# A change to a kernel

A Trainium2 kernel in raw Bass. Each change is traced through the code before it is run; then its result is given, and at the end why.

## The inputs

The reference program's inputs, by name, type and shape:

~~~text
L0_attn_x: float32 [4, 1024, 128]
L0_attn_norm_w: float32 [128]
L0_attn_in_proj_w: float32 [512, 128]
L0_attn_conv_w: float32 [256, 4]
L0_attn_conv_b: float32 [256]
L0_attn_x_proj_w: float32 [48, 256]
L0_attn_dt_proj_w: float32 [256, 16]
L0_attn_dt_proj_b: float32 [256]
L0_attn_A_log: float32 [256, 16]
L0_attn_D: float32 [256]
L0_attn_out_proj_w: float32 [128, 256]
L0_attn_norm_f_w: float32 [128]
L0_ffn_W1: float32 [8, 128, 512]
L0_ffn_b1: float32 [8, 512]
L0_ffn_W2: float32 [8, 512, 128]
L0_ffn_b2: float32 [8, 128]
L0_ffn_gate_W: float32 [128, 8]
L0_ffn_shared_W: float32 [128, 128]
L0_ffn_shared_b: float32 [128]
L0_ffn_gamma: float32 [128]
L0_ffn_beta: float32 [128]
L1_attn_Wq: float32 [16, 128, 8]
L1_attn_bq: float32 [16, 8]
L1_attn_Wk: float32 [16, 128, 8]
L1_attn_bk: float32 [16, 8]
L1_attn_Wv: float32 [16, 128, 8]
L1_attn_bv: float32 [16, 8]
L1_attn_Wo: float32 [128, 128]
L1_attn_bo: float32 [128]
L1_ffn_router_w: float32 [128, 64]
L1_ffn_w1: float32 [64, 128, 128]
L1_ffn_w2: float32 [64, 64, 128]
~~~

## The kernel

This version passes the check below. Parts that the changes do not touch are left out, as marked.

~~~python
from contextlib import ExitStack
import numpy as np
import concourse.bass as bass
from concourse import mybir
F32 = mybir.dt.float32
F32R = mybir.dt.float32r
BF16 = mybir.dt.bfloat16
I32 = mybir.dt.int32
U32 = mybir.dt.uint32
ALU = mybir.AluOpType
ACT = mybir.ActivationFunctionType
AX = mybir.AxisListType
# ... lines 13 to 16 left out
CH = 512
# ... lines 18 to 20 left out
def chunk(tile, i, n=CH):
    return tile[:, bass.ds(i * n, n)]
# ... lines 23 to 30 left out
def past(i, n=2):
    return not (isinstance(i, int) and i < n)
D_IN = 256
NST = 16
RANK = 16
TAPS = 4
RING = 4
# ... lines 38 to 43 left out
def filled(keep, done):
    return 16 * sum(s is done for _, s in zero_fills(keep))
def mamba_front(nc, io, keep):
    XN, U, DT, G, XT = keep["XN"], keep["U"], keep["DT"], keep["G"], keep["XT"]
    with ExitStack() as ctx:
        sb = lambda n, s, d=F32: ctx.enter_context(nc.sbuf_tensor("a_" + n, s, d))
        sem = lambda n: ctx.enter_context(nc.semaphore(n))
        bank = lambda n: ctx.enter_context(nc.psum_tensor(n, [P, CH], F32))
# ... lines 52 to 160 left out
        def _(act):
            nc.scalar.preload_act_table_set(LN_EXP)
            act.wait_ge(s_zero, 4)
            def square(i, k):
                if past(i):
                    act.wait_ge(s_ms, i - 1)
                nc.scalar.activation(SQ[:, k, :], chunk(XT, i), ACT.Square).then_inc(s_sq, 1)
            def inverse(i, k):
                act.wait_ge(s_ms, i + 1)
                if past(i):
# ... lines 171 to 174 left out
            def branch(b, h):
                for c in range(2):
                    act.wait_ge(s_xps, b * 4 + h * 2 + c + 1)
                    nc.scalar.activation(XB[:, c, bass.ds(b * pad + TAPS - 1 + h * CH, CH)], ps_x[c][:],
                                         ACT.Copy).then_inc(s_xb, 1)
# ... lines 180 to 194 left out
            nc.scalar.activation(dt_full[:].rearrange("p c n -> p (c n)"), ps_bc[0][:], ACT.Copy).then_inc(s_wc, 1)
# ... lines 196 to 202 left out
            def exps(i, k):
                act.wait_ge(s_bcps, i + 1)
                nc.scalar.activation(chunk(G, i), ps_bc[k][:], ACT.Copy).then_inc(s_hi, 1)
                for c in range(2):
                    act.wait_ge(s_dtps, i * 2 + c + 1)
                    if past(i):
# ... lines 209 to 213 left out
                for c in range(2):
                    act.wait_ge(s_e, i * 2 + c + 1)
                    if past(i):
# ... lines 217 to 220 left out
        def _(dve):
# ... lines 222 to 224 left out
            def normed(i, k):
                dve.wait_ge(s_r, i + 1)
                nc.vector.scalar_tensor_tensor(out=chunk(XN, i), in0=chunk(XT, i), scalar=norm_w[:, 0:1],
# ... lines 228 to 241 left out
                                                                 in1=out, op0=ALU.mult, op1=ALU.add)
                        ins.then_inc(s_cv if k == TAPS - 1 else s_tap, 1)
            dve.wait_ge(s_x[0], 16)
            normed(0, 0)
            normed(1, 1)
            dve.wait_ge(s_zero, 4 + 2 * BATCH)
            for b in range(1, BATCH):
                dve.wait_ge(s_x[b], 16)
                for h in range(2):
                    normed(b * 2 + h, h)
                    conv(b - 1, h)
            for h in range(2):
                conv(BATCH - 1, h)
            def add_ln(i, k):
                for c in range(2):
                    dve.wait_ge(s_l, i * 2 + c + 1)
                    dve.wait_ge(s_t2, i * 2 + c + 1)
                    nc.vector.tensor_tensor(chunk2(DT, c, i), chunk2(DT, c, i), L[:, k, c, :], ALU.add).then_inc(s_c, 1)
            def softplus(i, k):
                dve.wait_ge(s_hi, i + 1)
                nc.vector.scalar_tensor_tensor(out=chunk(G, i), in0=chunk(G, i).bitcast(F32), scalar=low[:, 0:1],
                                               in1=ps_bc[k][:], op0=ALU.mult, op1=ALU.add).then_inc(s_g, 1)
                for c in range(2):
                    dve.wait_ge(s_abs, i * 2 + c + 1)
                    nc.vector.tensor_scalar(chunk2(DT, c, i), ps_dt[k][c][:], dt_b[:, c:c + 1], 0.0,
                                            ALU.add, ALU.max).then_inc(s_rel, 1)
                for c in range(2):
                    dve.wait_ge(s_e, i * 2 + c + 1)
                    if past(i):
                        dve.wait_ge(s_t2, i * 2 + c - 3)
                    nc.vector.tensor_scalar(W[:, k, c, :], E[:, k, c, :], 1.0, -1.0, ALU.add, ALU.add).then_inc(s_t, 1)
                if past(i, 1):
                    add_ln(i - 1, 1 - k)
            dve.wait_ge(s_low, 4)
            twos(dve, NCH, softplus)
            add_ln(NCH - 1, 1)
        @block.tensor
        def _(pe):
            pe.wait_ge(s_zero, 3)
            def mean_square(i, k):
                pe.wait_ge(s_sq, i + 1)
                if past(i):
                    pe.wait_ge(s_lnr, i - 1)
                nc.tensor.matmul(ps_rms[k][:], ones[:], SQ[:, k, :], start=True, stop=True).then_inc(s_ms, 1)
            def x_branch(i):
                pe.wait_ge(s_xn, i + 1)
                for c in range(2):
                    if past(i, 1):
                        pe.wait_ge(s_xb, i * 2 + c - 1)
                    nc.tensor.matmul(ps_x[c][:], in_w[:, c * P:(c + 1) * P], chunk(XN, i),
                                     start=True, stop=True).then_inc(s_xps, 1)
            mean_square(0, 0)
            mean_square(1, 1)
            pe.wait_ge(s_w, 16 * 7)
            x_branch(0)
            with pe.Fori(1, NCH // 2) as j:
                for k in range(2):
                    mean_square(j * 2 + k, k)
                    x_branch(j * 2 + k - 1)
            x_branch(NCH - 1)
            for c in range(2):
                mm = nc.tensor.matmul(ps_bc[0][:, c * D_IN:(c + 1) * D_IN], xp_dt[:, c * P:(c + 1) * P], dt_w[:], start=True, stop=True)
            mm.then_inc(s_wp, 1)
            pe.wait_ge(s_wc, 1)
            pe.wait_ge(s_xp, 16 * 4)
            pe.wait_ge(s_xb, 2 * NCH)
            def x_proj(i, k):
                pe.wait_ge(s_u, i * 2 + 2)
                if past(i):
                    pe.wait_ge(s_g, i - 1)
                for c in range(2):
                    mm = nc.tensor.matmul(ps_bc[k][:], xp_bc[:, c, :], chunk2(U, c, i), start=c == 0, stop=c == 1)
                mm.then_inc(s_bcps, 1)
                for c in range(2):
                    if past(i):
                        pe.wait_ge(s_rel, i * 2 + c - 3)
                    for d in range(2):
                        mm = nc.tensor.matmul(ps_dt[k][c][:], dt_full[:, d, c * P:(c + 1) * P], chunk2(U, d, i), start=d == 0, stop=d == 1)
                    mm.then_inc(s_dtps, 1)
            twos(pe, NCH, x_proj)
# ... lines 322 to 329 stand in the diff
        sem = lambda n: ctx.enter_context(nc.semaphore(n))
        bank = lambda n: ctx.enter_context(nc.psum_tensor(n, [P, CH], F32))
        sel = sb("sel", [P, 2 * NST, P], F32R)
        ident, selw = keep["ident"], keep["selw"]
        A = sb("A", [P, 2, NST])
        Dw = sb("D", [P, 2])
        DU = sb("DU", [P, 2, 2, CH])
        dA = sb("dA", [P, 2, 2, CH])
        H = sb("H", [P, RING, 2, CH])
        B_sb = keep["X1"][:, RING * CH:(RING + 2) * CH].rearrange("p (k n) -> p k n", n=CH)
        inp = keep["X1"][:, (RING + 2) * CH:(RING + 4) * CH].rearrange("p (k n) -> p k n", n=CH)
        HC = sb("HC", [P, RING, 2, CH])
        diag = sb("diag", [P, 2, P])
        C_sb = keep["X1"][:, 0:RING * CH].rearrange("p (k n) -> p k n", n=CH)
        last = sb("last", [P, 2, NST])
        ps_in = [ctx.enter_context(nc.psum_tensor(f"ps_in{k}", [P, 2, CH], F32)) for k in range(2)]
        ps_b = [ps_in[k][:, 1, :] for k in range(2)]
        ps_c, ps_m = bank("ps_c"), bank("ps_m")
        ps_y = [bank(f"ps_y{c}") for c in range(2)]
        s_w = sem("s_weights")
        s_sel = sem("s_sel")
        s_a = sem("s_A")
        s_b = sem("s_b_spread")
        s_c = sem("s_c_spread")
        s_da = sem("s_decay")
        s_cs = sem("s_c_copied")
        s_du = sem("s_dt_u")
        s_in = sem("s_input")
        s_h = sem("s_state")
        s_hl = sem("s_state_saved")
        s_hc = sem("s_c_times_state")
        s_y = sem("s_y_added")
        s_out = sem("s_y_out")
        s_own = sem("s_own_step")
        s_zt = sem("s_zero_rows")
        zero = keep["X1"][:, T:T + ZERO]
        s_m, s_mc, s_mi = sem("s_b_spread_early"), sem("s_b_copied"), sem("s_input_by_pool")
        keep["used"] += [s_w, s_sel, s_a, s_b, s_c, s_da, s_cs, s_du, s_in, s_h, s_hl, s_hc, s_y, s_out, s_own, s_m, s_mc, s_mi, s_zt]
        ctx.enter_context(nc.allow_non_contiguous_dma(reason="small per-feature vectors"))
        block = ctx.enter_context(nc.Block())
        @block.sync
        def _(sp):
            sp.dma_start(A[:], io["A_log"].rearrange("(c p) n -> p c n", p=P)).then_inc(s_w, 16)
            sp.dma_start(Dw[:], io["D"].rearrange("(c p) -> p c", p=P)).then_inc(s_w, 16)
            for dst, src in zip(keep["back_w"], (io["in_wT"][:, D_IN:2 * D_IN], io["out_wT"].rearrange("(c p) n -> p c n", p=P),
                                                 io["norm_f_w"].rearrange("(p a) -> p a", a=1))):
                sp.dma_start(dst[:], src).then_inc(keep["s_kw"], 16)
            sp.wait_ge(s_zt, 1)
            for rows, done in zero_fills(keep):
                n, width = rows.shape
                sp.dma_start(rows.rearrange("(p a) n -> p (a n)", p=P), zero[:, 0:n // P * width]).then_inc(done, 16)
        @block.gpsimd
        def _(pool):
            nc.gpsimd.memset(zero, 0.0).then_inc(s_zt, 1)
            def times_c(i, g):
                pool.wait_ge(s_cs, i * N + g + 1)
                pool.wait_ge(s_h, i * 2 * N + 2 * g + 2)
                if past(i, 1) or g >= RING:
# ... lines 388 to 402 stand in the diff
                for h in range(2):
                    chunk_of(b, h)
        @block.scalar
        def _(act):
            nc.scalar.preload_act_table_set(LN_EXP)
            act.wait_ge(s_w, 32)
            nc.scalar.activation(A[:], A[:], ACT.Exp).then_inc(s_a, 1)
            act.wait_ge(s_a, 2)
            def save(g):
                nc.scalar.activation(last[:, :, g], H[:, g % RING, :, CH - 1], ACT.Copy).then_inc(s_hl, 1)
            def y_out(i):
                for c in (1, 0):
# ... lines 415 to 431 stand in the diff
                            save(g - 2)
                        elif h == 1 and g < 2:
                            save(N - 2 + g)
                        else:
                            act.sem_inc(s_own, 1)
                    for c in (1, 0):
                        out = (ps_in[k][:] if g in BY_POOL else dA[:, k])[:, c, :]
                        nc.scalar.activation(out, chunk2(DT, c, i), ACT.Exp,
                                             scale=A[:, c, g:g + 1]).then_inc(s_da, 1)
                    act.wait_ge(s_c, i * N + g + 1)
# ... lines 442 to 449 stand in the diff
            chunk_of(0, 1)
            with act.Fori(1, BATCH) as b:
                for h in range(2):
                    chunk_of(b, h)
            y_out(NCH - 1)
        @block.vector
        def _(dve):
            for q in range(4):
                nc.vector.tensor_copy(sel[:, :, q * 32:(q + 1) * 32], selw[:]).then_inc(s_sel, 1)
            dve.wait_ge(s_a, 1)
            nc.vector.tensor_scalar(A[:], A[:], -1.0, None, ALU.mult).then_inc(s_a, 1)
            dve.wait_ge(s_w, 32)
            for c in range(2):
                nc.vector.tensor_scalar(diag[:, c, :], ident[:], Dw[:, c:c + 1], None, ALU.mult).then_inc(s_sel, 1)
            def chunk_of(b, h):
                i = b * 2 + h
                both = lambda a: a[:, :, bass.ds(i * CH, CH)]
                nc.vector.tensor_tensor(DU[:, h], both(DT), both(U), ALU.mult).then_inc(s_du, 1)
                def input_of(g):
                    k = g % 2
                    dve.wait_ge(s_b, i * ND + by_dve(g) + 1)
                    if g == 0:
                        dve.wait_ge(s_du, i + 1)
                    if past(i, 1) or g >= 2:
                        dve.wait_ge(s_h, i * 2 * N + 2 * (g - 1))
                    nc.vector.tensor_tensor(ps_in[k][:], DU[:, h], row_wide(ps_b[k], 2), ALU.mult).then_inc(s_in, 1)
                def state(g, c):
                    k = g % 2
                    n = i * 2 * N + 2 * g
                    decay, new = dA[:, k], ps_in[k][:]
                    if g in BY_POOL:
# ... lines 481 to 487 stand in the diff
                            dve.wait_ge(s_hl, b * N + g - RING + 1)
                        elif h == 1 and g < RING:
                            dve.wait_ge(s_hl, b * N + N - RING + 1 + g)
                    dve.wait_ge(s_da, n + 2 - c)
                    if past(i, 1) or g >= RING:
                        dve.wait_ge(s_hc, n + 2 - c - 2 * RING)
                    nc.vector.tensor_tensor_scan(H[:, g % RING, c, :], decay[:, c, :], new[:, c, :],
                                                 last[:, c, g:g + 1] if h else 0.0, ALU.mult, ALU.add).then_inc(s_h, 1)
                input_of(0)
                for g in range(N):
                    state(g, 1)
                    if g + 1 < N and g + 1 not in BY_POOL:
                        input_of(g + 1)
                    state(g, 0)
            chunk_of(0, 0)
            chunk_of(0, 1)
            with dve.Fori(1, BATCH) as b:
                for h in range(2):
                    chunk_of(b, h)
        @block.tensor
        def _(pe):
            pe.wait_ge(s_sel, 6)
            def spread(i, g):
                k = g % 2
                if past(i, 1) or g >= 2:
                    pe.wait_ge(s_h, i * 2 * N + 2 * (g - 2) + 1)
                if g not in BY_POOL:
                    nc.tensor.matmul(ps_b[k], sel[:, g, :], chunk(G, i), start=True, stop=True).then_inc(s_b, 1)
# ... lines 516 to 525 stand in the diff
                        nc.tensor.matmul(ps_y[c][:], diag[:, c, :], chunk2(U, c, i), start=False, stop=False, skip_group_check=True)
                for c in (1, 0):
                    pe.wait_ge(s_hc, i * 2 * N + 2 * g + 2 - c)
                    if g == 0 and past(i, 1):
                        pe.wait_ge(s_out, i * 2 - c)
                    nc.tensor.matmul(ps_y[c][:], ident[:], HC[:, g % RING, c, :], start=g == 0, stop=g == N - 1,
                                     skip_group_check=True).then_inc(s_y, 1)
            def chunk_of(i, last):
                for g in range(N):
                    if g + 2 < N:
# ... lines 536 to 551 stand in the diff
                chunk_of(i, False)
            chunk_of(NCH - 1, True)
            add(NCH - 1, N - 1)
def mamba_back(nc, io, keep):
    XN, U, XT, X1 = keep["XN"], keep["U"], keep["XT"], keep["X1"]
    ones, ident, eps = keep["ones"], keep["ident"], keep["eps"]
    with ExitStack() as ctx:
        sb = lambda n, s, d=F32: ctx.enter_context(nc.sbuf_tensor("k_" + n, s, d))
        def sem(n):
            keep["used_too"].append(ctx.enter_context(nc.semaphore("k_" + n)))
            return keep["used_too"][-1]
        banks = lambda n: [ctx.enter_context(nc.psum_tensor(f"k_{n}{k}", [P, CH], F32)) for k in range(2)]
        z_w, out_w, norm_w = keep["back_w"]
        s_w = keep["s_kw"]
        centre = sb("centre", [P, P])
        SZ = sb("SZ", [P, 2, T])
        SQ = sb("SQ", [P, 2, CH])
        R = sb("R", [P, 2, CH])
        SQ2 = sb("SQ2", [P, 2, CH])
        R2 = sb("R2", [P, 2, CH])
        ps_o, ps_m, ps_c, ps_v = banks("ps_o"), banks("ps_m"), banks("ps_c"), banks("ps_v")
        ps_z = (ps_c, ps_v)
        s_z, s_sz, s_g, s_ce, s_o, s_t, s_sq, s_m = (sem(n) for n in (
            "z_psum", "silu_z", "gated", "centring", "out_psum", "out", "squares", "mean_square"))
        s_ln, s_r, s_n, s_x, s_c, s_q2, s_v, s_l2, s_r2, s_f = (sem(n) for n in (
            "ln", "inv_rms", "rms_normed", "x_added", "centred", "squares2", "variance", "ln2", "inv_std", "x1"))
        ctx.enter_context(nc.allow_non_contiguous_dma(reason="small per-feature vectors"))
        block = ctx.enter_context(nc.Block())
        def pipeline(*stages):
            for step in range(NCH + 4):
                for lag, stage in stages:
                    if 0 <= step - lag < NCH:
                        stage(step - lag, (step - lag) % 2)
        @block.gpsimd
        def _(pool):
            for used in keep["used"]:
                pool.sem_clear(used)
        @block.scalar
        def _(act):
            nc.scalar.preload_act_table(ACT.Silu)
            def silu(i, k):
                for c in range(2):
                    act.wait_ge(s_z, i * 2 + c + 1)
                    nc.scalar.activation(chunk2(SZ, c, i), ps_z[k][c][:], ACT.Silu).then_inc(s_sz, 1)
            twos(act, NCH, silu)
            nc.scalar.preload_act_table_set(LN_EXP)
            def squares(i, k):
                act.wait_ge(s_t, i + 1)
                if i >= 2:
                    act.wait_ge(s_m, i - 1)
                nc.scalar.activation(SQ[:, k, :], chunk(X1, i), ACT.Square).then_inc(s_sq, 1)
            def inv_rms(i, k):
                act.wait_ge(s_m, i + 1)
                if i >= 2:
                    act.wait_ge(s_n, i - 1)
                nc.scalar.activation(R[:, k, :], ps_m[k][:], ACT.Ln, bias=eps[:, 0:1]).then_inc(s_ln, 1)
                act.wait_ge(s_ln, i + 1)
                nc.scalar.activation(R[:, k, :], R[:, k, :], ACT.Exp, scale=-0.5).then_inc(s_r, 1)
            def squares2(i, k):
                act.wait_ge(s_c, i + 1)
                if i >= 2:
                    act.wait_ge(s_v, i - 1)
                nc.scalar.activation(SQ2[:, k, :], ps_c[k][:], ACT.Square).then_inc(s_q2, 1)
            def inv_std(i, k):
                act.wait_ge(s_v, i + 1)
                if i >= 2:
                    act.wait_ge(s_f, i - 1)
                nc.scalar.activation(R2[:, k, :], ps_v[k][:], ACT.Ln, bias=eps[:, 0:1]).then_inc(s_l2, 1)
                act.wait_ge(s_l2, i + 1)
                nc.scalar.activation(R2[:, k, :], R2[:, k, :], ACT.Exp, scale=-0.5).then_inc(s_r2, 1)
            pipeline((1, squares), (2, inv_rms), (3, squares2), (4, inv_std))
        @block.vector
        def _(dve):
            nc.vector.tensor_tensor(centre[:], ident[:], ones[:], ALU.subtract).then_inc(s_ce, 1)
            with dve.Fori(0, NCH) as i:
                for c in range(2):
                    dve.wait_ge(s_sz, i * 2 + c + 1)
                    nc.vector.tensor_tensor(chunk2(U, c, i), chunk2(U, c, i), chunk2(SZ, c, i), ALU.mult).then_inc(s_g, 1)
            dve.wait_ge(s_w, 48)
            def residual(i, k):
                dve.wait_ge(s_o, i + 1)
                nc.vector.tensor_tensor(chunk(X1, i), ps_o[k][:], chunk(XT, i), ALU.add).then_inc(s_t, 1)
            def rms_norm(i, k):
                dve.wait_ge(s_r, i + 1)
                dve.wait_ge(s_sq, i + 1)
                nc.vector.scalar_tensor_tensor(out=chunk(X1, i), in0=chunk(X1, i), scalar=norm_w[:, 0:1],
                                               in1=R[:, k, :], op0=ALU.mult, op1=ALU.mult).then_inc(s_n, 1)
                dve.wait_ge(s_n, i + 1)
                nc.vector.tensor_tensor(chunk(X1, i), chunk(X1, i), chunk(XT, i), ALU.add).then_inc(s_x, 1)
            def layer_norm(i, k):
                dve.wait_ge(s_r2, i + 1)
                nc.vector.tensor_tensor(chunk(X1, i), ps_c[k][:], R2[:, k, :], ALU.mult).then_inc(s_f, 1)
            pipeline((2, rms_norm), (0, residual), (4, layer_norm))
        @block.tensor
        def _(pe):
            pe.wait_ge(s_w, 48)
            def z_proj(i, k):
                for c in range(2):
                    if past(i):
                        pe.wait_ge(s_sz, i * 2 + c - 3)
                    nc.tensor.matmul(ps_z[k][c][:], z_w[:, c * P:(c + 1) * P], chunk(XN, i), start=True, stop=True).then_inc(s_z, 1)
# ... lines 653 to 661 left out
            def mean_square(i, k):
# ... lines 663 to 665 left out
                nc.tensor.matmul(ps_m[k][:], ones[:], SQ[:, k, :], start=True, stop=True).then_inc(s_m, 1)
            def centred(i, k):
# ... lines 668 to 670 left out
                nc.tensor.matmul(ps_c[k][:], centre[:], chunk(X1, i), start=True, stop=True).then_inc(s_c, 1)
# ... lines 672 to 677 left out
def mamba(nc, io, keep):
    with ExitStack() as ctx:
        sb = lambda n, s, d=F32: ctx.enter_context(nc.sbuf_tensor("m_" + n, s, d))
        own = dict(keep, used=[], back_w=(sb("z_w", [P, D_IN]), sb("out_w", [P, 2, P]), sb("norm_f_w", [P, 1])), XT=sb("XT", [P, T]), XN=sb("XN", [P, T]), U=sb("U", [P, 2, T]))
        with ExitStack() as inner:
            sb = lambda n, s, d=F32: inner.enter_context(nc.sbuf_tensor("m_" + n, s, d))
            own.update(DT=sb("DT", [P, 2, T]), G=sb("G", [P, T], F32R), selw=sb("selw", [P, 2 * NST, P // 4]))
# ... lines 685 to 687 left out
NT = T // P
# ... lines 689 to 699 left out
FIRSTB = [sum(n for _, _, n in QUADS[:q]) for q in range(NQ + 1)]
# ... lines 701 to 712 left out
def row_wide(ap, n):
    return ap.unsqueeze(1).broadcast_to([ap.shape[0], n, ap.shape[1]])
# ... lines 715 to 719 left out
def ffn(nc, io, keep):
# ... lines 721 to 723 left out
    with ExitStack() as ctx:
# ... lines 725 to 728 left out
        bank = lambda n: ctx.enter_context(nc.psum_tensor("f_" + n, [P, CH], F32))
# ... lines 730 to 773 left out
        XT = sb("XT", [P, 2, CH])
# ... lines 775 to 786 left out
        s_l, s_gelu, s_x1t, s_rt, s_d, s_exp, s_m, s_rk = (sem(n) for n in (
# ... lines 788 to 892 left out
        def _(act):
            nc.scalar.preload_act_table_set(LN_EXP)
            for i in range(NCH):
                act.wait_ge(s_tr, i + 1)
                nc.scalar.activation(X1t[:, i * PER:(i + 1) * PER, :].rearrange("p t n -> p (t n)"), ps_t[i % 2][:], ACT.Copy).then_inc(s_x1t, 1)
# ... lines 898 to 932 left out
            for i in range(NCH):
                act.wait_ge(s_x2, i + 1)
                nc.scalar.activation(chunk(X2, i), ps_t[i % 2][:], ACT.Copy).then_inc(s_x2c, 1)
        @block.vector
        def _(dve):
# ... lines 938 to 966 left out
            nc.vector.tensor_tensor(M[:].rearrange("p (e t) -> p t e", t=NT), oh[:, 0], oh[:, 1], ALU.add).then_inc(s_m, 1)
# ... lines 968 to 972 left out
            for g, (lo, hi) in enumerate(GROUPS):
                also(nc.vector.tensor_tensor(more[:, g], wide(seen[:, :, hi - 1], KMAX), row_wide(steps[:], E0), ALU.is_gt))
# ... lines 975 to 988 left out
            for g in range(NGR):
                also(nc.vector.tensor_tensor(ended[:, first:first + GBLK[g], :], row_wide(ends[0:1, g * E0:(g + 1) * E0], GBLK[g]),
# ... lines 991 to 1004 left out
            for i in range(NCH):
                dve.wait_ge(s_sh, i + 1)
                nc.vector.tensor_tensor(ACC[:, i * PER:(i + 1) * PER, :], ps_y[i % 2][:].rearrange("p (t n) -> p t n", n=P),
                                        row_wide(sh_b[:], PER), ALU.add).then_inc(s_shb, 1)
# ... lines 1009 to 1047 left out
            def combine(i):
# ... lines 1049 to 1052 left out
                mark(nc.vector.tensor_tensor(X1t[:, part, :], X1t[:, part, :], row_wide(beta[:], PER), ALU.add))
# ... lines 1054 to 1089 left out
            for q in range(NQ):
# ... lines 1091 to 1094 left out
                elif q == BESIDE + 1:
                    variance(0, combine(1))
                elif q == BESIDE + 2:
                    residual(0)
                elif q == BESIDE + 3:
                    normalise(0)
                elif q == NQ - 1:
                    variance(1, combine(5))
                elif q >= NQ - 4:
# ... lines 1104 to 1112 left out
        def _(pe):
# ... lines 1114 to 1124 left out
            pe.wait_ge(s_m, 1)
# ... lines 1126 to 1239 left out
def attn_project(nc, io, keep, dram):
    X2, Vt, Q, K = keep["X2"], keep["Vt"], keep["Q"], keep["K"]
    with ExitStack() as ctx:
        sb = lambda n, s, d=F32: ctx.enter_context(nc.sbuf_tensor("p_" + n, s, d))
        sem = lambda n: ctx.enter_context(nc.semaphore("p_" + n))
        bank = lambda n: ctx.enter_context(nc.psum_tensor("p_" + n, [P, CH], F32))
# ... lines 1246 to 1271 left out
        def _(pool):
            nc.gpsimd.memset(zero[:], 0.0).then_inc(s_z, 1)
            for i in range(NCH):
                if i >= 2:
                    pool.wait_ge(s_v, i - 1)
                nc.gpsimd.tensor_copy(stage[:, i % 2, :], chunk(X2, i)).then_inc(s_st, 1)
# ... lines 1278 to 1284 left out
        def _(act):
            act.wait_ge(s_w, 16 * 6)
            def split(i, k):
# ... lines 1288 to 1292 left out
                for x in range(2):
                    act.wait_ge(s_r, i * 2 + x + 1)
                    nc.scalar.activation(parts[:, i % RQ, x, 1, :], rest[:, k, x, :], ACT.Copy).then_inc(s_p1, 1)
# ... lines 1296 to 1301 left out
            for i in range(NCH):
                split(i, i % 2)
                if i in HEADS_AT:
                    heads(HEADS_AT.index(i))
        @block.vector
        def _(dve):
# ... lines 1308 to 1312 left out
            def split(i, k):
# ... lines 1314 to 1318 left out
                nc.vector.tensor_tensor(Vt[:, bass.ds(i * PER, PER), :], ps_v[k][:].rearrange("p (t n) -> p t n", n=P),
                                        row_wide(v_b, PER), ALU.add).then_inc(s_vt, 1)
# ... lines 1321 to 1324 left out
        def _(pe):
            pe.wait_ge(s_w, 16 * 6)
            def project(i, k):
                for x in range(2):
                    if past(i):
                        pe.wait_ge(s_r, i * 2 + x - 3)
                    nc.tensor.matmul(ps[k][x][:], w[x], chunk(X2, i), start=True, stop=True).then_inc(s_ps, 1)
                pe.wait_ge(s_st, i + 1)
                if past(i):
# ... lines 1334 to 1375 left out
def use_of(gi, kind, i=0):
    return BEGIN[gi] + [u[:2] for u in USES[gi]].index((kind, i))
# ... lines 1378 to 1387 left out
def pair_use(gi, n):
    return 2 * (gi * NB + n) + 2 * sum(at <= (gi, n) for at in TURNS)
# ... lines 1390 to 1393 left out
def attend_and_route(nc, io, keep, dram, slots):
    Vt, CX, ident, Q, K, s_ld = keep["Vt"], keep["CX"], keep["ident"], keep["Q"], keep["K"], keep["s_ld"]
    X, XM, ex, oh, w2 = keep["X2t"], keep["XM"], keep["over"], keep["oh"], keep["w2"]
    with ExitStack() as ctx:
        sb = lambda n, s, d=F32: ctx.enter_context(nc.sbuf_tensor("t_" + n, s, d))
        sem = lambda n: ctx.enter_context(nc.semaphore("t_" + n))
        bank = lambda n, m=1: ctx.enter_context(nc.psum_tensor("t_" + n, [P, m * CH], F32))
# ... lines 1401 to 1443 left out
        s_m, s_mb = sem("mask_f32"), sem("mask")
# ... lines 1445 to 1462 left out
        def _(sp):
# ... lines 1464 to 1476 left out
            for gi in range(TG):
# ... lines 1478 to 1484 left out
                elif g == 1:
# ... lines 1486 to 1492 left out
        def _(pool):
            nc.gpsimd.memset(VG[:].rearrange("p k t n -> p (k t n)"), 0.0).then_inc(s_m, 1)
            nc.gpsimd.memset(maskf[:], 0.0).then_inc(s_m, 1)
            pool.wait_ge(s_m, 2)
            nc.gpsimd.affine_select(out=maskf[:], in_=maskf[:], compare_op=ALU.is_ge, fill=NEG, base=0,
                                    pattern=[[-1, P]], channel_multiplier=1).then_inc(s_m, 1)
            nc.gpsimd.memset(VG[:].rearrange("p k t (j n) -> p (k t j) n", n=VW)[:, :, DK:DK + 1], 1.0).then_inc(s_m, 1)
            pool.wait_ge(s_m, 4)
# ... lines 1501 to 1510 left out
            nc.gpsimd.iota(iota_i, pattern=[[0, QTR], [1, E1]], base=0, channel_multiplier=0).then_inc(s_m, 1)
            nc.gpsimd.iota(dest_i, pattern=[[P * TOPK, NT], [1, TOPK]], base=-BEYOND, channel_multiplier=TOPK).then_inc(s_m, 1)
            nc.gpsimd.memset(trif, 1.0).then_inc(s_m, 1)
            pool.wait_ge(s_m, 7)
            nc.gpsimd.affine_select(out=trif, in_=trif, compare_op=ALU.is_gt, fill=0.0, base=0,
                                    pattern=[[1, P]], channel_multiplier=-1).then_inc(s_m, 1)
# ... lines 1517 to 1541 left out
            for gi in range(TG):
                for n, (c, kt, r) in enumerate(BLOCKS):
                    if n == 2 and gi + 1 < TG:
                        v_group(gi + 1)
                    if n == 5 and gi % NG == 1:
# ... lines 1547 to 1549 left out
                        nc.gpsimd.tensor_tensor(rows, rows, row_wide(bo[:], QTR), ALU.add).then_inc(s_bo, 1)
# ... lines 1551 to 1572 left out
        def _(act):
# ... lines 1574 to 1576 left out
            def context(gi, c):
# ... lines 1578 to 1580 left out
                nc.scalar.activation(CT[:, c, :], ps_c[:], ACT.Copy).then_inc(s_ev, 1)
            def turned(q, k):
                for p in range(2):
# ... lines 1584 to 1586 left out
                    elif q:
                        act.wait_ge(s_p1, route_use(q - 1, "logits") + 1)
                    nc.scalar.activation(CXT[:, p, :], ps_s[p][:, 0:CH], ACT.Copy).then_inc(s_exp, 1)
# ... lines 1590 to 1599 left out
            for gi in range(TG):
                q = gi // NG - 1
                for n, (c, kt, r) in enumerate(BLOCKS):
                    wd = CH - r * P
                    if q >= 0 and (gi % NG, n) in TURN:
                        turned(q, TURN.index((gi % NG, n)))
# ... lines 1606 to 1625 left out
        def _(dve):
            dve.sem_inc(s_mx, BANKS1)
            dve.sem_inc(s_mp, 1)
            dve.wait_ge(s_m, 3)
# ... lines 1630 to 1790 left out
            dve.wait_ge(s_m, 8)
# ... lines 1792 to 1802 left out
            for gi in range(TG):
# ... lines 1804 to 1809 left out
                for k, (kind, i, n, _) in enumerate(USES[gi]):
# ... lines 1811 to 1816 left out
                    elif kind == "max":
                        parts(gi + 1, use)
                    elif kind == "context":
                        divide(gi - i, i, use)
                    elif kind == "out":
# ... lines 1822 to 1824 left out
                    elif kind == "logits":
                        logits_copy(q, use, 0, QTR)
                        beside = choose(q, 0, QTR)
                    elif i == 0:
# ... lines 1829 to 1860 left out
        def _(pe):
# ... lines 1862 to 1946 left out
            for gi in range(TG):
# ... lines 1948 to 1950 left out
                for n in range(NB):
                    if q >= 0 and (g, n) in TURN:
                        for p in range(2):
                            turn_rows(q, TURN.index((g, n)), p)
                    for x in range(4):
                        if x < 2:
                            scores(gi, n, x)
                        elif x == 2 and gi * NB + n >= LAG:
                            product((gi * NB + n - LAG) // NB, (n - LAG) % NB)
                        for k, (kind, i, *when) in enumerate(USES[gi]):
# ... lines 1961 to 1965 left out
                            elif kind == "max":
                                turn_max(gi + 1, use)
                            elif kind == "context":
                                turn_context(gi - i, i, use)
                            elif kind == "out":
                                project(q, i, use)
                            elif kind == "logits":
# ... lines 1973 to 2002 left out
def moe_experts(nc, io, keep, slots, out4, last_rows):
    ident, w1, w2, over, overT = keep["ident"], keep["w1"], keep["w2"], keep["over"], keep["overT"]
    RX = 4
    with ExitStack() as ctx:
        sb = lambda n, s, d=F32: ctx.enter_context(nc.sbuf_tensor("e_" + n, s, d))
        sem = lambda n: ctx.enter_context(nc.semaphore("e_" + n))
        bank = lambda n: ctx.enter_context(nc.psum_tensor("e_" + n, [P, CH], F32))
# ... lines 2010 to 2041 left out
        def _(sp):
            def load(i, r):
                if past(i, RX):
# ... lines 2045 to 2062 left out
        def _(act):
            nc.scalar.preload_act_table(ACT.Silu)
            def x_copy(i, k):
                act.wait_ge(s_x, i + 1)
                if past(i):
                    act.wait_ge(s_u, i - 1)
                nc.scalar.activation(xT[:, k, :], ps_x[k][:], ACT.Copy).then_inc(s_xc, 1)
            def silu(i, k):
                act.wait_ge(s_u, i + 1)
                if past(i):
# ... lines 2073 to 2075 left out
            def h_copy(i, k):
                act.wait_ge(s_t, i + 1)
                if past(i):
                    act.wait_ge(s_y, i - 1)
                nc.scalar.activation(HT[:, k].rearrange("p c n -> p (c n)"), ps_t[k][:, 0:GE // 2 * P], ACT.Copy).then_inc(s_tc, 1)
            def last_row(i, k):
                act.wait_ge(s_yc, i + 1)
                if past(i):
                    act.wait_ge(s_yl[k], (i - k) * 8)
                nc.scalar.activation(YL[96:P, k, :], ps_y[k][96:P, :], ACT.Copy).then_inc(s_l, 1)
# ... lines 2086 to 2088 left out
            def step(i, k):
# ... lines 2090 to 2093 left out
                if past(i, 1):
# ... lines 2095 to 2098 left out
            for c in range(NT // 2 // PER):
                act.wait_ge(s_ot, c + 1)
                nc.scalar.activation(overT[:, c * PER:(c + 1) * PER, :].rearrange("p t n -> p (t n)"), ps_x[c % 2][:], ACT.Copy).then_inc(s_oc, 1)
# ... lines 2102 to 2138 left out
        def _(pe):
            pe.wait_ge(keep["s_ew"], 16 * (NGE + 2))
            def turn(i, k, r):
                pe.wait_ge(s_ld[r], (i - r) * (16 // RX) + 16)
                if past(i):
# ... lines 2144 to 2147 left out
            def up(i, k):
                pe.wait_ge(s_xc, i + 1)
                if past(i):
# ... lines 2151 to 2155 left out
            def turn_hidden(i, k):
                pe.wait_ge(s_h, i + 1)
                if past(i):
# ... lines 2159 to 2162 left out
            def down(i, k):
                pe.wait_ge(s_tc, i + 1)
                if past(i):
# ... lines 2166 to 2171 left out
            def step(i, k, r):
                turn(i + 1, 1 - k, (r + 1) % RX)
                up(i, k)
                if past(i, 1):
# ... lines 2176 to 2192 left out
def moe_combine(nc, io, keep, out4, last_rows, out):
    X, XM, ident, overT = keep["X2t"], keep["XM"], keep["ident"], keep["overT"]
    NP = NT // PER
    with ExitStack() as ctx:
# ... lines 2197 to 2199 left out
        last = sb("last", [P, 2, P])
# ... lines 2201 to 2205 left out
        s_ld = [sem(f"rows_loaded{c}") for c in range(NP)]
# ... lines 2207 to 2211 left out
        def _(pool):
            nc.gpsimd.memset(last[:], 0.0).then_inc(s_z, 1)
        @block.sync
        def _(sp):
            sp.wait_ge(s_z, 1)
            for h in range(2):
                sp.dma_start(last[h * E1:(h + 1) * E1, h, :], last_rows).then_inc(s_ll, 16)
            for c in range(NP):
# ... lines 2220 to 2226 left out
        def _(pe):
            pe.wait_ge(s_ll, 32)
            for c in range(NP):
# ... lines 2230 to 2235 left out
                for u in range(PER):
                    t = c * PER + u
                    mm = nc.tensor.matmul(ps[c % 4][:, u * P:(u + 1) * P], overT[:, t // 2, :], last[:, t % 2, :],
# ... lines 2239 to 2330 left out
~~~

## The check

Each version is built for the chip and then run in the instruction-level simulator with its race detector on. The run must end, and the outputs must be finite and agree with the reference within bounds. A version can fail by a data race, a semaphore race, a deadlock, NaN or inf, wrong values, a read of memory that it has not written, or a refusal by the build. The simulator fills memory that was never written with NaN and refuses most reads of bytes that still belong to an earlier tile.

## Change 1, to the kernel above

~~~diff
--- before.py
+++ after.py
@@ -322,8 +322,9 @@
 def mamba_scan(nc, io, keep):
     U, DT, G = keep["U"], keep["DT"], keep["G"]
     N = NST
-    BY_POOL = [g for g in range(N) if g % 4 == 3]
-    by_dve = lambda g: g // 4 * 3 + min(g % 4, 3)
+    BY_POOL = [2, 5, 8, 11, 14]
+    NP = len(BY_POOL)
+    by_dve = lambda g: g - sum(x < g for x in BY_POOL)
     ND = by_dve(N)
     with ExitStack() as ctx:
         sb = lambda n, s, d=F32: ctx.enter_context(nc.sbuf_tensor("s_" + n, s, d))
@@ -388,15 +389,17 @@
                     pool.wait_ge(s_y, i * 2 * N + 2 * (g - RING) + 2)
                 nc.gpsimd.tensor_tensor(HC[:, g % RING], H[:, g % RING], row_wide(C_sb[:, g % RING, :], 2), ALU.mult).then_inc(s_hc, 2)
             def input_of(i, h, g):
-                pool.wait_ge(s_mc, i * len(BY_POOL) + g // 4 + 1)
+                j = BY_POOL.index(g)
+                pool.wait_ge(s_mc, i * NP + j + 1)
                 if g == BY_POOL[0]:
                     pool.wait_ge(s_du, i + 1)
-                nc.gpsimd.tensor_tensor(inp, DU[:, h], row_wide(B_sb[:, g // 4 % 2, :], 2), ALU.mult).then_inc(s_mi, 2)
+                nc.gpsimd.tensor_tensor(inp, DU[:, h], row_wide(B_sb[:, (h * NP + j) % 2, :], 2), ALU.mult).then_inc(s_mi, 2)
             def chunk_of(b, h):
+                input_of(b * 2 + h, h, BY_POOL[0])
                 for g in range(N):
-                    if g + 3 in BY_POOL:
+                    times_c(b * 2 + h, g)
+                    if g in BY_POOL[:-1]:
                         input_of(b * 2 + h, h, g + 3)
-                    times_c(b * 2 + h, g)
             chunk_of(0, 0)
             chunk_of(0, 1)
             with pool.Fori(1, BATCH) as b:
@@ -415,17 +418,17 @@
                     act.wait_ge(s_y, i * 2 * N + 2 * N - c)
                     act.sem_inc(s_own, 1)
                     nc.scalar.activation(chunk2(U, c, i), ps_y[c][:], ACT.Copy).then_inc(s_out, 1)
-            def b_copy(i, g):
-                act.wait_ge(s_m, i * len(BY_POOL) + g // 4 + 1)
-                if past(i, 1) or g >= 8:
-                    act.wait_ge(s_mi, i * 2 * len(BY_POOL) + 2 * (g // 4 - 1))
-                nc.scalar.activation(B_sb[:, g // 4 % 2, :], ps_m[:], ACT.Copy).then_inc(s_mc, 1)
+            def b_copy(i, h, j):
+                act.wait_ge(s_m, i * NP + j + 1)
+                if past(i, 1) or j >= 2:
+                    act.wait_ge(s_mi, 2 * (i * NP + j - 1))
+                nc.scalar.activation(B_sb[:, (h * NP + j) % 2, :], ps_m[:], ACT.Copy).then_inc(s_mc, 1)
             def chunk_of(b, h):
                 i = b * 2 + h
                 for g in range(N):
                     k = g % 2
                     if g == 0:
-                        b_copy(i, BY_POOL[0])
+                        b_copy(i, h, 0)
                     if past(i, 1) or g >= 2:
                         act.wait_ge(s_h, i * 2 * N + 2 * (g - 1))
                         if h == 0 and g >= 2:
@@ -442,8 +445,8 @@
                     if past(i, 1) or g >= RING:
                         act.wait_ge(s_hc, i * 2 * N + 2 * (g - RING + 1))
                     nc.scalar.activation(C_sb[:, g % RING, :], ps_c[:], ACT.Copy).then_inc(s_cs, 1)
-                    if g in BY_POOL[:-1]:
-                        b_copy(i, g + 4)
+                    if g + 1 in BY_POOL[:-1]:
+                        b_copy(i, h, BY_POOL.index(g + 1) + 1)
                     if g == 2 and past(i, 1):
                         y_out(i - 1)
             chunk_of(0, 0)
@@ -481,7 +484,7 @@
                         decay, new = ps_in[k][:], inp
                     if c == 1:
                         if g in BY_POOL:
-                            dve.wait_ge(s_mi, i * 2 * len(BY_POOL) + 2 * (g // 4) + 2)
+                            dve.wait_ge(s_mi, 2 * (i * NP + BY_POOL.index(g) + 1))
                         else:
                             dve.wait_ge(s_in, i * ND + by_dve(g) + 1)
                         if h == 0 and g >= RING:
@@ -516,10 +519,10 @@
                 if past(i, 1) or g >= 1:
                     pe.wait_ge(s_cs, i * N + g)
                 nc.tensor.matmul(ps_c[:], sel[:, N + g, :], chunk(G, i), start=True, stop=True).then_inc(s_c, 1)
-            def spread_early(i, g):
-                if past(i, 1) or g >= 4:
-                    pe.wait_ge(s_mc, i * len(BY_POOL) + g // 4)
-                nc.tensor.matmul(ps_m[:], sel[:, g, :], chunk(G, i), start=True, stop=True).then_inc(s_m, 1)
+            def spread_early(i, j):
+                if past(i, 1) or j >= 1:
+                    pe.wait_ge(s_mc, i * NP + j)
+                nc.tensor.matmul(ps_m[:], sel[:, BY_POOL[j], :], chunk(G, i), start=True, stop=True).then_inc(s_m, 1)
             def add(i, g):
                 if g == N // 2:
                     for c in range(2):
@@ -536,16 +539,16 @@
                         spread(i, g + 2)
                     elif not last:
                         spread(i + 1, g + 2 - N)
-                    if g + 6 in BY_POOL:
-                        spread_early(i, g + 6)
-                    elif g + 6 - N in BY_POOL and not last:
-                        spread_early(i + 1, g + 6 - N)
+                    if g + 4 in BY_POOL[1:]:
+                        spread_early(i, BY_POOL.index(g + 4))
+                    elif g == N - 3 and not last:
+                        spread_early(i + 1, 0)
                     if g > 0:
                         add(i, g - 1)
                     elif past(i, 1):
                         add(i - 1, N - 1)
             spread(0, 0)
-            spread_early(0, BY_POOL[0])
+            spread_early(0, 0)
             spread(0, 1)
             chunk_of(0, False)
             with pe.Fori(1, NCH - 1) as i:
~~~

### Trace

1. Diff by hunk.
 - Hunk 1: `BY_POOL = [2, 5, 8, 11, 14]`, new `NP` (5), new `by_dve`; `ND` follows.
 - Hunk 2 (Pool): `input_of` uses index `j`, `s_mc`, `s_mi`, and the `B_sb` slot `(h * NP + j) % 2`. `chunk_of` makes input 2 first, then input g+3 after `times_c(g)`; `inp` is touched.
 - Hunk 3 (ScalarE): `b_copy(i, h, j)` uses `s_m`, `s_mi`, `B_sb`, `ps_m`.
 - Hunk 4 (ScalarE): later copies are called when `g + 1 in BY_POOL[:-1]`.
 - Hunk 5 (VectorE): the `s_mi` target in `state`.
 - Hunk 6 (TensorE): `spread_early(i, j)` uses `s_mc`, `ps_m`, `s_m`.
 - Hunk 7 (TensorE): where `spread_early` is issued in the chunk loop, and the prologue call.

2. Hunk 1, the counts. Is `by_dve` dense over the remaining steps? g = 0, 1, 3, 4, 6, 7, 9, 10, 12, 13, 15 give 0 to 10, and `by_dve(16)` = 16 - 5 = 11 = `ND`. `s_b` and `s_in` rise once for each of those steps, so the targets `i * ND + by_dve(g) + 1` match.

3. Hunk 1, the banks. Pool steps now fall on k = 0, 1, 0, 1, 0 where all were odd before. ScalarE writes the decay into `ps_in[k]` after `act.wait_ge(s_h, i * 2 * N + 2 * (g - 1))`, so both scans of g-2, the previous user of that k, are finished. TensorE's next `ps_b[k]` write, for g+2, waits for `2 * g + 1` scans, that is state(g, 1), the only reader of that second bank. VectorE's next `input_of` waits for both halves. Each scan has one PSUM operand: decay in PSUM with `inp` in SBUF, or the reverse, which meets the Trainium skill's PSUM rule of at most one PSUM tensor input per VectorE instruction. The alternating banks hold.

4. Hunk 2, the single `inp`. Can input g+3 overwrite it while step g still reads it? `input_of(g + 3)` is issued after `times_c(g)`, which holds at `pool.wait_ge(s_h, i * 2 * N + 2 * g + 2)`; both scans of g are then done. Input 2 of the next chunk follows `times_c(15)`, after all 32 scans. That wait closes it.

5. Hunks 2, 3 and 5, the `B_sb` slots. With n = i * 5 + j, h = 0 gives slots 0, 1, 0, 1, 0 and h = 1 gives 1, 0, 1, 0, 1; the next b starts at 0 again, so the slot is n mod 2. The copy of n waits for `s_mi` >= 2(n - 1), so input n - 2, last reader of the slot, is done. Pool waits `s_mc` >= n + 1. VectorE's target 2(n + 1) is the completion of input n, at two per instruction. All consistent.

6. Hunks 4, 6 and 7 pair producers with consumers of `ps_m`. ScalarE calls copies thus: j = 0 at the start of g = 0; j = 1 at the end of g = 1 (g + 1 = 2, index 0, plus 1); j = 2 at the end of 4; j = 3 at the end of 7; j = 4 at the end of 10. TensorE issues early spreads thus: j = 0 in the prologue; j = 1 in loop trip g = 1 (g + 4 = 5); j = 2 in trip 4; j = 3 in trip 7; j = 4 in trip 10; the next chunk's j = 0 in trip 13. Numbers and `s_m` targets agree. The question is whether trip G of TensorE can reach its early spread while ScalarE stands at the end of its own trip G.

7. TensorE's trip order is `spread(i, g + 2)`, then `spread_early`, then `add`. `spread` contains
 `if past(i, 1) or g >= 1:` / `pe.wait_ge(s_cs, i * N + g)`
 before the matmul into the single bank `ps_c`. Chunk 0 runs as follows.
 - Prologue: spread(0) has no `s_cs` wait; early j = 0 makes `s_m` = 1; spread(1) needs `s_cs` >= 1.
 - Trip 0: spread(2) needs `s_cs` >= 2.
 - Trip 1: spread(3) needs `s_cs` >= 3, and only after it comes `spread_early(0, 1)`, which would make `s_m` = 2.

8. ScalarE in chunk 0:
 - g = 0: `b_copy` j = 0 waits `s_m` >= 1, met. Decays are written; `s_c` >= 1 is met; the C copy makes `s_cs` = 1.
 - g = 1: decays; `s_c` >= 2 comes from spread(1), which `s_cs` = 1 releases. The C copy makes `s_cs` = 2. Then `if g + 1 in BY_POOL[:-1]` holds for g = 1, and `b_copy(0, 0, 1)` waits `act.wait_ge(s_m, i * NP + j + 1)`, that is `s_m` >= 2.
 The third `s_cs` increment is the C copy of g = 2, which lies after that wait in ScalarE's program.

9. Can anything else break the tie? `s_cs` is raised only by the `C_sb` activation on ScalarE, and `s_m` only by the matmul in `spread_early` on TensorE. TensorE stands at `s_cs` >= 3 with `s_cs` = 2; ScalarE stands at `s_m` >= 2 with `s_m` = 1. Both queues hold their waits in program order. The Trainium skill's TensorE page allows only LDWEIGHTS to move ahead, with matmuls kept in order, and nothing carries the early matmul past the blocked `ps_c` matmul before it. The cycle is closed.

10. Would VectorE or Pool leave an escape? VectorE finishes the scans of steps 0 and 1; state 2 then needs the decay of g = 2, which ScalarE never writes. Pool finishes input 2 and `times_c` for 0 and 1, then stops for state 2. Neither raises `s_m` or `s_cs`.

11. Was the margin present before? Formerly the copy for step 7 came at the end of ScalarE trip 3, and TensorE issued that spread in trip 1 after needing only `s_cs` >= 3, which trip 2 supplies. The new pairing puts both in the same trip G: spread(G + 2) needs G + 2 C copies while ScalarE has made G + 1. The shortfall is one in every such trip (1, 4, 7, 10), starting in chunk 0.

12. Weighing. Counts, slots, banks and `inp` reuse all close, and no unordered access appears before the stop. The circular wait between TensorE's spread(3) and ScalarE's `b_copy` j = 1 is certain on every schedule and occurs in the first chunk of the scan. The lines involved are all printed. The forecast is a deadlock.

Verdict before the run: it deadlocks (chance of passing: 3 in 100).

### Result

The version deadlocked.

~~~text
DeadlockException: Deadlock detected!
simulate(): machine quiescent with 42 timeline(s) still parked — deadlock:
  core 0 I-1043: parked on SemWait { wait: SyncWait { sync_type: semaphore, id: 164, ant_name: Some("s_c_copied"), wait_mode: sem_ge_imm, wait_value: Some(3), wait_reg: None }, receive_overhead_ns: 8 }
  core 0 I-1535: parked on SemWait { wait: SyncWait { sync_type: semaphore, id: 174, ant_name: Some("s_b_spread_early"), wait_mode: sem_ge_imm, wait_value: Some(2), wait_reg: None }, receive_overhead_ns: 8 }
  core 0 I-2332: parked on SemWait { wait: SyncWait { sync_type: semaphore, id: 163, ant_name: Some("s_decay"), wait_mode: sem_ge_imm, wait_value: Some(5), wait_reg: None }, receive_overhead_ns: 7 }
[cut]
~~~

## Trying a fix

Steps 7 to 9 found this: `s_c_copied` >= 3 is TensorE's spread(3), `s_b_spread_early` >= 2 is ScalarE's second B copy, and `s_decay` >= 5 is VectorE's state(2, 1). The message is cut. Moving the early spread one trip ahead cures it without delaying a copy.

~~~diff
--- before.py
+++ after.py
@@ -540,6 +540,6 @@
                     elif not last:
                         spread(i + 1, g + 2 - N)
-                    if g + 4 in BY_POOL[1:]:
-                        spread_early(i, BY_POOL.index(g + 4))
+                    if g + 5 in BY_POOL[1:]:
+                        spread_early(i, BY_POOL.index(g + 5))
                     elif g == N - 3 and not last:
                         spread_early(i + 1, 0)
~~~

Early spreads 1 to 4 move to trips 0, 3, 6 and 9. Each follows a spread that needs only the C copy made just before the matching B copy, so the cycle opens. Its `s_mc` target belongs to a copy at least two trips earlier, so `ps_m` is free. No count changes. The next chunk's spread at trip 13 still follows the fifth copy. The remaining risk is a fault in left-out lines or a race that the early stop hid; a pass is likely. Chance of passing: 90 in 100.

The patched version passed the check.

The pass confirms that the moved early spread ends the stop in the simulator; the patched version was not run on a chip. The patch cures the fault and gives up no overlap and no part of the change. Calling `b_copy` one trip later would also do by the counts (not run).

"TensorE's spread(3)" misreads I-1043. Its number lies below ScalarE's I-1535, and Pool's block is written first, so it is likely Pool's `times_c(0, 2)`. TensorE's own line would then be in the cut part; its stop at spread(3) follows from the code and from ScalarE's line.

"at least two trips earlier" fails for trip 0, whose `s_mc` target is the copy made at the start of that same trip.

## Why change 1 failed

A wait holds back everything behind it in its engine's program order, so a producer must not stand behind a wait whose increments come, directly or through other engines, only after the wait for that producer. The rule comes from the code. Before the change TensorE issued each early spread of its chunk loop at least two trips before ScalarE copied it. The Trainium skill's TensorE page says that only LDWEIGHTS is pulled ahead and matmuls stay in order, so a chip would hang too.

The trace in hindsight. The forecast was right. Steps 7 to 9 decided it, and they hold.

Step 10 is false where it says Pool "stops for state 2": `times_c(0, 2)` first meets `pool.wait_ge(s_cs, i * N + g + 1)`, that is 3 against 2, ahead of its `s_h` wait. The conclusion there stands, as Pool raises neither semaphore of the cycle. Its account of VectorE agrees with the message.

Step 3 is false where it calls state(g, 1) "the only reader of that second bank": in a step that is not Pool's, `input_of(g)` reads `ps_b[k]` there too. The conclusion stands, as state(g, 1) waits for `s_in` of that input, so its scan count covers that read.

The failing run settles the stop in chunk 0; the trips 4, 7 and 10 that step 11 lists were not reached in it. The patched version passes with the counts, slots, banks and `inp` reuse of steps 2 to 5 unchanged, which agrees with those steps. No deciding step rested on left-out lines.

To carry over. When a change moves a producer and its consumer in two engines' loops that also exchange another semaphore, count, for the first trip in which both are reached, what each engine has raised when it reaches its wait, including waits placed ahead of the producer in the same trip.
